# Transformer with linear attention, mixture of experts and six windowed-attention layers

A Trainium2 kernel in raw Bass, and a series of changes to it. Each change is traced through the code, then its result is given.

Activations stay in SBUF as `X` and `H`, with channels on partitions and 4,096 tokens along the free dimension. TensorE, ScalarE, VectorE and GpSimd each run their own program through nine opening phases and then six layers, a layer being windowed attention over 32 tiles of 128 tokens followed by a feed-forward pass over 8 groups of 512. Inside a phase the engines are ordered by step semaphores that start at one, so a wait for `n + 1` means that the previous trip is done and a wait for `n + 2` that this one is. Between phases `end_phase` drains each of the four engines and waits until `s_phase` has all four increments. SBUF is reused across phases by closing one scope of tensors before the next one opens.

## The inputs

The reference program's inputs, by name, type and shape:

~~~text
L0_attn_x: float32 [4, 1024, 128]
L0_attn_qkv_w: float32 [128, 384]
L0_attn_qkv_b: float32 [384]
L0_attn_out_w: float32 [128, 128]
L0_attn_out_b: float32 [128]
L0_attn_norm1_w: float32 [128]
L0_attn_norm2_w: float32 [128]
L0_attn_mlp_w1: float32 [128, 512]
L0_attn_mlp_b1: float32 [512]
L0_attn_mlp_w2: float32 [512, 128]
L0_attn_mlp_b2: float32 [128]
L0_ffn_router_w: float32 [8, 128]
L0_ffn_router_bias: float32 [8]
L0_ffn_sw1: float32 [128, 256]
L0_ffn_sw3: float32 [128, 256]
L0_ffn_sw2: float32 [256, 128]
L0_ffn_ew1: float32 [8, 128, 128]
L0_ffn_ew2: float32 [8, 128, 128]
L0_c: float32 [4, 128]
L0_wmod: float32 [128, 768]
L1_attn_Wq: float32 [128, 128]
L1_attn_Wk: float32 [128, 128]
L1_attn_Wv: float32 [128, 128]
L1_attn_Wo: float32 [128, 128]
L1_attn_Wg: float32 [128, 128]
L1_attn_bg: float32 [128]
L1_ffn_Wqkv: float32 [6, 128, 3072]
L1_ffn_q_scale: float32 [6, 64]
L1_ffn_k_scale: float32 [6, 64]
L1_ffn_Wo: float32 [6, 1024, 128]
L1_ffn_ln_g: float32 [6, 128]
L1_ffn_ln_b: float32 [6, 128]
L1_ffn_W1: float32 [6, 128, 682]
L1_ffn_b1: float32 [6, 682]
L1_ffn_W2: float32 [6, 341, 128]
L1_ffn_b2: float32 [6, 128]
L1_c: float32 [4, 128]
L1_wmod: float32 [128, 768]
~~~

## The kernel

This version passes the check below. Parts that the changes do not touch are left out, as marked.

~~~python
from contextlib import ExitStack
import concourse.bass as bass
from concourse import mybir
F32 = mybir.dt.float32
BF16 = mybir.dt.bfloat16
ALU = mybir.AluOpType
ACT = mybir.ActivationFunctionType
AX = mybir.AxisListType
ds = bass.ds
P = 128
B, L, C = 4, 1024, 128
N = B * L
TPB = L // P
NT = N // P
GW = 512
NG = N // GW
GPB = L // GW
HEADS = 16
HD = C // HEADS
VW = 32
F_MLP = 4 * C // P
EXPERTS = 8
SHARED = 256 // P
DEPTH = 6
DH = 64
INNER = HEADS * DH
PAIRS = HEADS // 2
WIN = 32
NWIN = P // WIN
KEYS = 2 * WIN
HALO = WIN
DIN = int(C * 4 * 2 / 3)
CH = [(0, 128), (128, 128), (256, DIN - 256)]
XSW = HALO + L + 4
QK_SCALE = 8.0
NEG = -3.0e38
VB_W = 2 * DH + 2
def build(nc, a, out):
    ctx = ExitStack()
    with ctx:
        def sb(name, shape, dt=F32, scope=ctx):
            return scope.enter_context(nc.sbuf_tensor(name, shape, dt))
        primed = []
        def sem(name):
            return ctx.enter_context(nc.semaphore(name))
        def step(name):
            primed.append(sem(name))
            return primed[-1]
        X = sb("X", [P, N])
        H = sb("H", [P, N])
        XSA = sb("XSA", [P, B * XSW])
        XSF = sb("XSF", [P, B * XSW])
# ... lines 53 to 134 left out
        sgT = sb("sgT", [EXPERTS, GW], scope=dense)
        combT = sb("combT", [P, GW], scope=dense)
        dense.close()
        early.close()
        late = ExitStack()
        rope = sb("rope", [P, 2, TPB, 2 * DH], scope=late)
        ropel = sb("ropel", [P, 2, TPB, 2 * DH], scope=late)
        wmask = sb("wmask", [P, 2, GW], BF16, scope=late)
        identh = sb("identh", [P, P], BF16, scope=late)
        kbd = sb("kbd", [P, PAIRS, 2, HALO + P], scope=late)
        Vbd = sb("Vbd", [P, NWIN, PAIRS, VB_W], scope=late)
        work = ExitStack()
        xt = sb("xt", [P, HALO + P], scope=work)
        sqk = sb("sqk", [P, 2, INNER], scope=work)
        ss = sb("ss", [P, 2, HEADS], scope=work)
        ssm = sb("ssm", [P, 2, HEADS], scope=work)
        rqk = sb("rqk", [P, 2, HEADS], scope=work)
        qkn = sb("qkn", [P, 2, INNER], scope=work)
        m1 = sb("m1", [P, 2, INNER], scope=work)
        qT = sb("qT", [P, PAIRS, P], scope=work)
        smax = sb("smax", [P, HEADS], scope=work)
        ssub = sb("ssub", [P, INNER], scope=work)
        pE = sb("pE", [P, INNER], scope=work)
        pT = sb("pT", [P, PAIRS, P], scope=work)
        orec = sb("orec", [P, HEADS], scope=work)
        On = sb("On", [P, INNER], scope=work)
        OTs = sb("OTs", [P, PAIRS, P], scope=work)
        m2 = sqk
        rot = m1
        work.close()
        ffn = ExitStack()
        fx = sb("fx", [P, 2, GW], scope=ffn)
        gl = sb("gl", [P, 3, GW], scope=ffn)
        hg = sb("hg", [P, 3, GW], scope=ffn)
        ffn.close()
        late.close()
        PS = ctx.enter_context(nc.psum_tensor("PS", [P, 8, GW], F32))
        s_load = sem("s_load")
        s_load2 = sem("s_load2")
        s_wa = sem("s_wa")
        s_wf = sem("s_wf")
        s_out = sem("s_out")
        s_const = sem("s_const")
        s_phase = sem("s_phase")
        s_silu = sem("s_silu")
        s_modps = sem("s_modps")
        s_mod = sem("s_mod")
        n_mean, n_xc, n_sq, n_var = step("n_mean"), step("n_xc"), step("n_sq"), step("n_var")
        n_ve, n_ln, n_r, n_used, n_out = step("n_ve"), step("n_ln"), step("n_r"), step("n_used"), step("n_out")
        a_ht, a_qk, a_qf, a_kf = step("a_ht"), step("a_qk"), step("a_qf"), step("a_kf")
        a_abs, a_exp, a_ln, a_qsp = sem("a_abs"), step("a_exp"), step("a_ln"), step("a_qsp")
        a_kv, a_ktok, a_v, a_qcs = step("a_kv"), step("a_ktok"), step("a_v"), step("a_qcs")
        a_bd, a_s, a_pm, a_o = step("a_bd"), step("a_s"), step("a_pm"), step("a_o")
        a_oc, a_ot, a_nrm, a_rec = step("a_oc"), step("a_ot"), step("a_nrm"), step("a_rec")
        a_ctx, a_ct, a_st, a_stm = step("a_ctx"), step("a_ct"), step("a_st"), step("a_stm")
        a_state, a_done, a_zero = step("a_state"), step("a_done"), step("a_zero")
        d_wo, d_h, d_up, d_act = step("d_wo"), step("d_h"), step("d_up"), step("d_act")
        d_y, d_h2, d_x = step("d_y"), step("d_h2"), step("d_x")
# ... lines 193 to 230 left out
        def load_attention(sp, l):
            sp.dma_start(Wqkv[:, :], a["Wqkv"][ds(l, 1), :, :].rearrange("o p n -> (o p) n")).then_inc(s_wa, 16)
            sp.dma_start(Wo6[:, :, :], a["Wo"][ds(l, 1), :, :, :].rearrange("o p c n -> (o p) c n")).then_inc(s_wa, 16)
            sp.dma_start(qks[:, :, :], a["qks"][ds(l, 1), :, :].broadcast_to([P, 2, DH])).then_inc(s_wa, 16)
        def load_ffn(sp, l):
            sp.dma_start(W1[:, :], a["W1"][ds(l, 1), :, :].rearrange("o p n -> (o p) n")).then_inc(s_wf, 16)
            sp.dma_start(W2[:, :, :], a["W2"][ds(l, 1), :, :, :].rearrange("o p c n -> (o p) c n")).then_inc(s_wf, 16)
            sp.dma_start(lncol[:, :], a["lncol"][ds(l, 1), :, :].rearrange("o p n -> (o p) n")).then_inc(s_wf, 16)
            sp.dma_start(b1col[:, :], a["b1col"][ds(l, 1), :, :].rearrange("o p n -> (o p) n")).then_inc(s_wf, 16)
            sp.dma_start(b2col[:, :], a["b2col"][ds(l, 1), :, :].rearrange("o p n -> (o p) n")).then_inc(s_wf, 16)
        def settle(eng):
            eng.wait_ge(n_used, 1)
        def end_phase(eng, n):
            settle(eng)
            eng.drain().then_inc(s_phase, 1)
            eng.wait_ge(s_phase, 4 * n + 4)
            settle(eng)
        PH_MOD, PH_PREP0, PH_ATT0, PH_MLP, PH_MOE, PH_PREP1, PH_ATT1, PH_WO1, PH_ZERO = range(9)
        PH_LAYERS = 9
        PH_FIN = PH_LAYERS + 2 * DEPTH
        LN_PREP0, ST_PREP0 = 0, 0
        LN_MLP, ST_MLP = NG, 2 * NG
        LN_MOE, ST_MOE = NG, 3 * NG
        LN_PREP1, ST_PREP1 = 2 * NG, 4 * NG
        LN_WO1, ST_WO1 = 3 * NG, 5 * NG
        LN_FFN, ST_FFN = 4 * NG, 6 * NG
        def mean_pe(pe, src, u, bank):
            pe.wait_ge(n_xc, u + 1)
            pe.matmul(PS[:, bank, :], onesm[:, :], src, start=True, stop=True).then_inc(n_mean, 1)
        def centre_dve(dve, src, u, su, bank):
            dve.wait_ge(n_mean, u + 2)
            dve.wait_ge(n_used, su + 1)
            dve.tensor_tensor(xc[:, :], src, PS[:, bank, :], ALU.subtract).then_inc(n_xc, 1)
        def square_act(act, src, su):
            act.wait_ge(n_var, su + 1)
            act.activation(sq[:, :], src, ACT.Square).then_inc(n_sq, 1)
        def var_pe(pe, su, bank):
            pe.wait_ge(n_sq, su + 2)
            pe.wait_ge(n_ve, su + 1)
            pe.matmul(PS[:, bank, :], onesm[:, :], sq[:, :], start=True, stop=True).then_inc(n_var, 1)
        def eps_dve(dve, su, bank, eps):
            dve.wait_ge(n_var, su + 2)
            dve.wait_ge(n_r, su + 1)
            dve.tensor_scalar(ve[:, :], PS[:, bank, :], eps, None, ALU.add).then_inc(n_ve, 1)
        def rsqrt_act(act, su):
            act.wait_ge(n_ve, su + 2)
            act.wait_ge(n_used, su + 1)
            act.activation(rs[:, :], ve[:, :], ACT.Ln).then_inc(n_ln, 1)
            act.wait_ge(n_ln, su + 2)
            act.activation(rs[:, :], rs[:, :], ACT.Exp, scale=-0.5).then_inc(n_r, 1)
        def affine_dve(dve, dst, u, su, scale, shift):
            dve.wait_ge(n_r, su + 2)
            dve.wait_ge(n_out, u + 1)
            dve.tensor_tensor(xn[:, :], xc[:, :], rs[:, :], ALU.mult).then_inc(n_used, 1)
            dve.wait_ge(n_used, su + 2)
            dve.tensor_scalar(dst, xn[:, :], scale, shift, ALU.mult, ALU.add).then_inc(n_out, 1)
        def group(t, g):
            return t[:, ds(g * GW, GW)]
        def xs_group(t, g, shift=0):
            return (g // GPB) * XSW + (g % GPB) * GW + (HALO + shift)
        def modcol(block, which, g):
            return mod[:, block, which, ds(g // GPB, 1)]
        SHIFT_A, SCALE_A, GATE_A, SHIFT_B, SCALE_B, GATE_B = range(6)
        def la_pe(pe, i, n, cosine):
# ... lines 295 to 311 left out
            for q in range(4):
                mm = pe.matmul(PS[:, 2 + q, :], kf[:, :], Qbd[:, 4 * q:4 * q + 4, :].rearrange("p h t -> p (h t)"),
                               start=True, stop=True)
            mm.then_inc(a_s, 1)
            pe.wait_ge(a_oc, n + 1)
            pe.wait_ge(a_state, n + 1)
# ... lines 318 to 341 left out
        def la_act(act, i, n, cosine):
            act.wait_ge(a_st, n + 1)
            act.activation(ht[:, :], XSF[:, ds(i * P, P)], ACT.Copy).then_inc(a_ht, 1)
            act.wait_ge(a_qk, n + 2)
            if cosine:
# ... lines 347 to 358 left out
                act.activation(spl[:, :, :], spe[:, :, :], ACT.Ln, bias=1.0).then_inc(a_ln, 1)
            act.wait_ge(a_o, n + 2)
            act.wait_ge(a_ot, n + 1)
            act.activation(oT[:, :, :].rearrange("p a t -> p (a t)"), PS[:, 6, :], ACT.Copy).then_inc(a_oc, 1)
            act.wait_ge(a_ct, n + 2)
            dst = XSA if cosine else H
            act.activation(dst[:, ds(i * P, P)], PS[:, 1, 0:P], ACT.Copy).then_inc(a_done, 1)
        def la_pool(pool, i, n, cosine):
            pool.wait_ge(a_qf, n + 2)
            pool.wait_ge(a_s, n + 1)
            settle(pool)
            for h in range(HEADS):
                ins = pool.tensor_scalar(Qbd[:, h, :], qf[:, :], hmask[:, h:h + 1], 1.0, ALU.mult, ALU.mult)
            ins.then_inc(a_bd, 1)
        def la_dve(dve, i, n, cosine):
            kinds = 2 if cosine else 1
            w = HEADS * (HD + 1)
            dve.wait_ge(a_st, n + 1)
            if not cosine:
                dve.wait_ge(a_ln, i + 2)
                dve.wait_ge(a_bd, n + 1)
# ... lines 380 to 400 left out
            ins.then_inc(a_qcs, 1)
            dve.wait_ge(a_s, n + 2)
            dve.tensor_tensor(Pm[:, :, :], PS[:, 2:6, :].rearrange("p b (h t) -> p (b h) t", t=P),
                              cmask[:, 0 if cosine else 1, :].unsqueeze(1).broadcast_to([P, HEADS, P]),
# ... lines 405 to 414 left out
            dve.tensor_scalar(nrm[:, :], o[:, :, HD], 1e-6, None, ALU.add).then_inc(a_nrm, 1)
            dve.wait_ge(a_nrm, n + 2)
            dve.reciprocal(rec[:, :], nrm[:, :]).then_inc(a_rec, 1)
            dve.wait_ge(a_rec, n + 2)
            dve.tensor_tensor(ctxt[:, :].rearrange("p (h d) -> p h d", d=HD), o[:, :, 0:HD],
                              rec[:, :].unsqueeze(2).broadcast_to([P, HEADS, HD]), ALU.mult).then_inc(a_ctx, 1)
        def la_clear(dve, bt, n):
            dve.wait_ge(a_state, n + 1)
            dve.memset(state[:, :, :, :], 0.0).then_inc(a_zero, 1)
            dve.wait_ge(a_zero, bt + 2)
        def mlp_a_pe(pe, g):
            pe.wait_ge(d_h, g + 1)
            pe.matmul(PS[:, 2, :], wo0[:, :], group(XSA, g), start=True, stop=True).then_inc(d_wo, 1)
            var_pe(pe, ST_MLP + g, 1)
        def mlp_b_pe(pe, g):
            pe.wait_ge(n_used, ST_MLP + g + 2)
            for f in range(F_MLP):
                pe.wait_ge(d_act, F_MLP * g + f + 1)
                pe.matmul(PS[:, 3 + f, :], mw1[:, f * P:(f + 1) * P], hin[:, ds(g % 2, 1), :],
                          start=True, stop=True).then_inc(d_up, 1)
            pe.wait_ge(d_h2, g + 1)
            for f in range(F_MLP):
                pe.wait_ge(d_act, F_MLP * g + f + 2)
                mm = pe.matmul(PS[:, 7, :], mw2[:, f, :], hidm[:, f, :], start=(f == 0), stop=(f == F_MLP - 1))
            mm.then_inc(d_y, 1)
        def mlp_a_act(act, g):
            act.wait_ge(d_h, g + 2)
            square_act(act, group(H, g), ST_MLP + g)
            rsqrt_act(act, ST_MLP + g)
        def mlp_b_act(act, g):
            for f in range(F_MLP):
                act.wait_ge(d_up, F_MLP * g + f + 2)
                act.wait_ge(d_y, g + 1)
                act.activation(hidm[:, f, :], PS[:, 3 + f, :], ACT.Gelu_apprx_tanh,
                               bias=cols0[:, 4 + f:5 + f]).then_inc(d_act, 1)
        def mlp_a_dve(dve, g):
            su = ST_MLP + g
            dve.wait_ge(d_wo, g + 2)
            dve.scalar_tensor_tensor(group(H, g), PS[:, 2, :], cols0[:, 0:1], group(H, g), ALU.add, ALU.add).then_inc(d_h, 1)
            eps_dve(dve, su, 1, 1e-6)
            dve.wait_ge(n_r, su + 2)
            dve.wait_ge(d_up, F_MLP * g + 1)
            dve.scalar_tensor_tensor(hin[:, ds(g % 2, 1), :], group(H, g).unsqueeze(1), cols0[:, 2:3],
                                     rs[:, :].unsqueeze(1), ALU.mult, ALU.mult).then_inc(n_used, 1)
        def mlp_b_dve(dve, g):
            dve.wait_ge(d_y, g + 2)
            dve.scalar_tensor_tensor(group(H, g), PS[:, 7, :], cols0[:, 3:4], group(H, g), ALU.add, ALU.add).then_inc(d_h2, 1)
            dve.wait_ge(d_h2, g + 2)
            dve.scalar_tensor_tensor(group(X, g), group(H, g), modcol(0, GATE_A, g), group(X, g),
                                     ALU.mult, ALU.add).then_inc(d_x, 1)
        ITEMS = SHARED + EXPERTS
        def moe_router_pe(pe, g):
            pe.wait_ge(n_out, LN_MOE + g + 2)
            pe.wait_ge(e_cTs, g + 1)
            pe.matmul(PS[0:EXPERTS, 2, :], wr[:, :], hin[:, ds(g % 2, 1), :], start=True, stop=True).then_inc(e_lg, 1)
            pe.wait_ge(e_sg, g + 2)
            settle(pe)
            for t in range(4):
                mm = pe.transpose(PS[:, 2, t * EXPERTS:(t + 1) * EXPERTS], sgT[:, t * P:(t + 1) * P],
                                  ident[0:EXPERTS, 0:EXPERTS])
            mm.then_inc(e_sgt, 1)
        def moe_weights_pe(pe, g):
            pe.wait_ge(e_comb, g + 2)
            for t in range(4):
                mm = pe.transpose(PS[0:EXPERTS, 2, t * P:(t + 1) * P], comb[:, t, :], ident[:, :])
            mm.then_inc(e_cT, 1)
        def moe_up_pe(pe, g, k):
            c = ITEMS * g + k
            pe.wait_ge(e_mul, c)
            if k < SHARED:
                first, second, rhs2 = sw1[:, k * P:(k + 1) * P], sw3[:, k * P:(k + 1) * P], hin[:, ds(g % 2, 1), :]
            else:
                first, second, rhs2 = ew1[:, k - SHARED, :], esel[:, k - SHARED, :], combT[:, :]
            if k == SHARED:
                pe.wait_ge(e_cTs, g + 2)
            pe.matmul(PS[:, 3 + k % 2, :], first, hin[:, ds(g % 2, 1), :], start=True, stop=True)
            pe.matmul(PS[:, 5 + k % 2, :], second, rhs2, start=True, stop=True).then_inc(e_u, 1)
        def moe_down_pe(pe, g, k):
            pe.wait_ge(e_mul, ITEMS * g + k + 2)
            if k == 0:
                pe.wait_ge(e_x, g + 1)
            w = sw2[:, k, :] if k < SHARED else ew2[:, k - SHARED, :]
            pe.matmul(PS[:, 7, :], w, hid2[:, k % 2, :], start=(k == 0), stop=(k == ITEMS - 1)).then_inc(e_down, 1)
        def moe_act(act, g, k):
            c = ITEMS * g + k
            act.wait_ge(e_u, c + 2)
            act.wait_ge(e_mul, c)
            act.activation(hid[:, k % 2, :], PS[:, 3 + k % 2, :], ACT.Silu if k < SHARED else ACT.Gelu).then_inc(e_act, 1)
        def moe_mul_dve(dve, g, k):
            c = ITEMS * g + k
            dve.wait_ge(e_act, c + 2)
            dve.wait_ge(e_down, c)
            dve.tensor_tensor(hid2[:, k % 2, :], hid[:, k % 2, :], PS[:, 5 + k % 2, :], ALU.mult).then_inc(e_mul, 1)
        ROUTE = 12
        def moe_route_dve(dve, g):
            k = [0]
            def link(ins):
                k[0] += 1
                ins.then_inc(e_dve, 1)
                dve.wait_ge(e_dve, ROUTE * g + k[0] + 1)
# ... lines 515 to 532 left out
            link(dve.reciprocal(den[:, 1, :], den[:, 1, :]))
            link(dve.tensor_tensor(den[:, 3, :], den[:, 1, :], den[:, 2, :], ALU.mult))
            dve.tensor_tensor(gsel[:, :, :], ssel[:, :, :], den[:, 3, :].unsqueeze(2).broadcast_to([P, 4, EXPERTS]), ALU.mult)
            link(dve.tensor_tensor(gelse[:, :, :], selm[:, :, :], den[:, 4, :].unsqueeze(2).broadcast_to([P, 4, EXPERTS]), ALU.mult))
            assert k[0] == ROUTE
            dve.tensor_tensor(comb[:, :, :], gsel[:, :, :], gelse[:, :, :], ALU.add).then_inc(e_comb, 1)
            dve.wait_ge(e_cT, g + 2)
            dve.tensor_copy(combT[0:EXPERTS, :], PS[0:EXPERTS, 2, :]).then_inc(e_cTs, 1)
        def xt_pool(pool, i, n):
            pool.wait_ge(t_vb, n + 1)
            off = pool.snap((i // TPB) * XSW + (i % TPB) * P)
            pool.tensor_copy(xt[:, :], XSA[:, ds(off, HALO + P)]).then_inc(t_xt, 1)
        def two_banks(first, width=GW):
            return PS[:, first:first + 2, :].rearrange("p b n -> p (b n)")
        def qk_pe(pe, i, n):
            pe.wait_ge(t_xt, n + 2)
            pe.wait_ge(t_qTc, n + 1)
            for j in range(2):
                mm = pe.matmul(PS[:, j, :], xt[:, HALO:HALO + P], Wqkv[:, j * GW:(j + 1) * GW], start=True, stop=True)
            mm.then_inc(t_q, 1)
            pe.wait_ge(t_kTc, n + 1)
            for j in range(2):
                mm = pe.matmul(PS[:, 2 + j, :], xt[:, HALO:HALO + P], Wqkv[:, INNER + j * GW:INNER + (j + 1) * GW],
                               start=True, stop=True)
            mm.then_inc(t_k, 1)
        def v_pe(pe, i, n):
            pe.wait_ge(t_nq, n + 2)
            for j in range(2):
                mm = pe.matmul(PS[:, j, :], xt[:, HALO:HALO + P], Wqkv[:, 2 * INNER + j * GW:2 * INNER + (j + 1) * GW],
                               start=True, stop=True)
            mm.then_inc(t_va, 1)
            pe.wait_ge(t_nk, n + 2)
            for j in range(2):
                mm = pe.matmul(PS[:, 2 + j, :], xt[:, 0:P], Wqkv[:, 2 * INNER + j * GW:2 * INNER + (j + 1) * GW],
                               start=True, stop=True)
            mm.then_inc(t_vb, 1)
        def eight_transposes(pe, bank, src):
            for j in range(8):
                mm = pe.transpose(PS[:, bank + j // 4, (j % 4) * P:(j % 4 + 1) * P], src(j), ident[:, :])
            return mm
        def pT_pe(pe, i, n):
            pe.wait_ge(t_exp, n + 2)
            pe.wait_ge(t_h, n + 1)
            eight_transposes(pe, 4, lambda j: pE[:, j * P:(j + 1) * P]).then_inc(t_pT, 1)
        OB = [(5, 0), (5, 1), (6, 0), (6, 1), (6, 2), (7, 0), (7, 1), (7, 2)]
        def pv_pe(pe, i, n):
            pe.wait_ge(t_pTc, n + 2)
            pe.wait_ge(t_vac, n + 2)
            pe.wait_ge(t_vbc, n + 2)
            for p in range(PAIRS):
                bank, at = OB[p]
                for w in range(NWIN):
                    mm = pe.matmul(PS[WIN * w:WIN * (w + 1), bank, at * VB_W:(at + 1) * VB_W],
                                   pT[:, p, WIN * w:WIN * (w + 1)], Vbd[:, w, p, :], start=True, stop=True)
            mm.then_inc(t_o, 1)
        def oT_pe(pe, i, n):
            pe.wait_ge(t_on, n + 2)
            eight_transposes(pe, 6, lambda j: On[:, j * P:(j + 1) * P]).then_inc(t_oT, 1)
        def qkT_pe(pe, i, n):
            pe.wait_ge(t_rotq, n + 2)
            pe.wait_ge(t_vac, n + 2)
            eight_transposes(pe, 0, lambda j: rot[:, 0, j * P:(j + 1) * P]).then_inc(t_qT, 1)
            pe.wait_ge(t_rotk, n + 2)
            pe.wait_ge(t_vbc, n + 2)
            eight_transposes(pe, 2, lambda j: rot[:, 1, j * P:(j + 1) * P]).then_inc(t_kT, 1)
        def wo_pe(pe, i, n):
            pe.wait_ge(t_oTc, n + 2)
            pe.wait_ge(t_pTc, n + 2)
            for c in range(PAIRS):
                mm = pe.matmul(PS[:, 4, 0:P], Wo6[:, c, :], OTs[:, c, :], start=(c == 0), stop=(c == PAIRS - 1))
            mm.then_inc(t_y, 1)
# ... lines 604 to 617 left out
        def first_half_pe(pe, i, n):
            qk_pe(pe, i, n)
        def sqq_act(act, i, n):
            act.wait_ge(t_q, n + 2)
            act.wait_ge(t_rotk, n + 1)
            act.wait_ge(t_rotq, n + 1)
            act.activation(sqk[:, 0, :], two_banks(0), ACT.Square).then_inc(t_sqq, 1)
        def sqk_act(act, i, n):
            act.wait_ge(t_k, n + 2)
            act.activation(sqk[:, 1, :], two_banks(2), ACT.Square).then_inc(t_sqk, 1)
        def root_act(act, i, n, k):
            sm, ln, root, used = ((t_smq, t_lnq, t_rq, t_nq), (t_smk, t_lnk, t_rk, t_nk))[k]
            act.wait_ge(sm, n + 2)
            act.wait_ge(used, n + 1)
            act.activation(rqk[:, k, :], ssm[:, k, :], ACT.Ln).then_inc(ln, 1)
            act.wait_ge(ln, n + 2)
            act.activation(rqk[:, k, :], rqk[:, k, :], ACT.Exp, scale=-0.5).then_inc(root, 1)
        def exp_act(act, i, n):
            act.wait_ge(t_sub, n + 2)
            act.wait_ge(t_pT, n + 1)
            act.activation(pE[:, :], ssub[:, :], ACT.Exp).then_inc(t_exp, 1)
        def pTc_act(act, i, n):
            act.wait_ge(t_pT, n + 2)
            act.wait_ge(t_o, n + 1)
            act.activation(pT[:, :, :].rearrange("p c t -> p (c t)"), two_banks(4), ACT.Copy).then_inc(t_pTc, 1)
        def v_windows(act, bank, windows):
            for half, w in enumerate(windows):
                v = PS[64 * half:64 * half + KEYS, bank:bank + 2, :].rearrange("p b (c d) -> p (b c) d", d=2 * DH)
                for hd in range(2):
                    ins = act.activation(Vbd[64 * hd:64 * hd + KEYS, w, :, hd * DH:(hd + 1) * DH],
                                         v[:, :, hd * DH:(hd + 1) * DH], ACT.Copy)
            return ins
        def vc_act(act, i, n):
            act.wait_ge(t_o, n + 1)
            act.wait_ge(t_va, n + 2)
            v_windows(act, 0, (1, 3)).then_inc(t_vac, 1)
            act.wait_ge(t_vb, n + 2)
            v_windows(act, 2, (0, 2)).then_inc(t_vbc, 1)
        def oTc_act(act, i, n):
            act.wait_ge(t_oT, n + 2)
            act.wait_ge(t_y, n + 1)
            act.activation(OTs[:, :, :].rearrange("p c t -> p (c t)"), two_banks(6), ACT.Copy).then_inc(t_oTc, 1)
        def qkTc_act(act, i, n):
            act.wait_ge(t_s, n + 1)
            act.activation(kbd[:, :, :, 0:HALO], kbd[:, :, :, P:P + HALO], ACT.Copy).then_inc(t_halo, 1)
            act.wait_ge(t_qT, n + 2)
            act.activation(qT[:, :, :].rearrange("p c t -> p (c t)"), two_banks(0), ACT.Copy).then_inc(t_qTc, 1)
            act.wait_ge(t_kT, n + 2)
            act.wait_ge(t_halo, n + 2)
# ... lines 667 to 670 left out
        def heads(ap, width):
            return ap.rearrange("p (h d) -> p h d", d=width)
# ... lines 673 to 684 left out
        def softmax_dve(dve, i, n):
            dve.wait_ge(t_s, n + 2)
            dve.tensor_reduce(smax[:, :], heads(two_banks(6), KEYS), AX.X, ALU.max).then_inc(t_max, 1)
            dve.wait_ge(t_max, n + 2)
            dve.wait_ge(t_exp, n + 1)
            dve.tensor_tensor(heads(ssub[:, :], KEYS), heads(two_banks(6), KEYS),
                              smax[:, :].unsqueeze(2).broadcast_to([P, HEADS, KEYS]), ALU.subtract).then_inc(t_sub, 1)
        def red_dve(dve, i, n):
            dve.wait_ge(t_sqq, n + 2)
            dve.wait_ge(t_smq, n + 1)
            dve.tensor_reduce(ss[:, 0, :], heads(sqk[:, 0, :], DH), AX.X, ALU.add).then_inc(t_redq, 1)
            dve.wait_ge(t_sqk, n + 2)
            dve.wait_ge(t_smk, n + 1)
            dve.tensor_reduce(ss[:, 1, :], heads(sqk[:, 1, :], DH), AX.X, ALU.add).then_inc(t_redk, 1)
        def scale_dve(dve, i, n):
            for k, (root, done) in enumerate(((t_rq, t_nq), (t_rk, t_nk))):
                dve.wait_ge(root, n + 2)
                dve.wait_ge(t_m, n + 1)
                dve.tensor_tensor(heads(qkn[:, k, :], DH), heads(two_banks(2 * k), DH),
                                  rqk[:, k, :].unsqueeze(2).broadcast_to([P, HEADS, DH]), ALU.mult).then_inc(done, 1)
        def rotate_dve(dve, i, n):
            dve.wait_ge(t_nk, n + 2)
            dve.wait_ge(t_redk, n + 2)
            dve.wait_ge(t_kT, n + 1)
            T = dve.snap(i % TPB) if not isinstance(i, int) else i % TPB
            half = DH // 2
            def table(c):
                return ropel[:, c, ds(T, 1), :].rearrange("p o (k d) -> p (o k) d", k=2)\
                    .unsqueeze(2)
            full = [P, 2, HEADS, DH]
            part = [P, 2, HEADS, half]
            v = qkn[:, :, :].rearrange("p k (h d) -> p k h d", d=DH)
            w1 = m1[:, :, :].rearrange("p k (h d) -> p k h d", d=DH)
            w2 = m2[:, :, :].rearrange("p k (h d) -> p k h d", d=DH)
            dve.tensor_tensor(w1, v, table(0).broadcast_to(full), ALU.mult)
            dve.tensor_tensor(w2[:, :, :, 0:half], v[:, :, :, half:DH], table(1)[:, :, :, 0:half].broadcast_to(part), ALU.mult)
            dve.tensor_tensor(w2[:, :, :, half:DH], v[:, :, :, 0:half], table(1)[:, :, :, half:DH].broadcast_to(part),
                              ALU.mult).then_inc(t_m, 1)
        def onorm_dve(dve, i, n):
# ... lines 724 to 734 left out
            for p0, cnt, o in spans:
                for s in range(2):
                    ins = dve.tensor_tensor(
                        On[:, :].rearrange("p (c d) -> p c d", d=2 * DH)[:, p0:p0 + cnt, s * DH:(s + 1) * DH],
                        o[:, :, s * DH:(s + 1) * DH],
                        orec[:, :].rearrange("p (c s) -> p c s", s=2)[:, p0:p0 + cnt, s:s + 1].broadcast_to([P, cnt, DH]), ALU.mult)
            ins.then_inc(t_on, 1)
        def resid_dve(dve, i, n):
            dve.wait_ge(t_y, n + 2)
            h = H[:, ds(i * P, P)]
            dve.tensor_tensor(h, h, PS[:, 4, 0:P], ALU.add).then_inc(t_h, 1)
        def floor_pool(pool, i, n):
            for k, (red, sm, ln) in enumerate(((t_redq, t_smq, t_lnq), (t_redk, t_smk, t_lnk))):
                pool.wait_ge(red, n + 2)
                pool.wait_ge(ln, n + 1)
                pool.tensor_scalar(ssm[:, k, :], ss[:, k, :], 1e-24, 1.0 / (QK_SCALE * QK_SCALE) if k == 0 else 1.0,
                                   ALU.max, ALU.mult).then_inc(sm, 1)
        def rotate_pool(pool, i, n):
            pool.wait_ge(t_m, n + 2)
            pool.tensor_tensor(rot[:, 0, :], m1[:, 0, :], m2[:, 0, :], ALU.add).then_inc(t_rotq, 1)
            pool.tensor_tensor(rot[:, 1, :], m1[:, 1, :], m2[:, 1, :], ALU.add).then_inc(t_rotk, 1)
        def shift_copies(pool, dst, off, src, done, n):
            w = src.shape[-1]
            pool.tensor_copy(dst[0:64, ds(off, w)], src[0:64, :])
            pool.tensor_copy(dst[64:128, ds(off + 1, w)], src[64:128, :]).then_inc(done, 1)
            pool.wait_ge(done, n + 2)
        def xs_pool(pool, i, n):
            pool.wait_ge(t_h, n + 2)
            off = pool.snap((i // TPB) * XSW + (i % TPB) * P + HALO) if not isinstance(i, int) else \
                (i // TPB) * XSW + (i % TPB) * P + HALO
            shift_copies(pool, XSF, off, H[:, ds(i * P, P)], t_xs, n)
        def att_pe(pe, i, n, new, old):
            if new:
                qk_pe(pe, i, n)
            if old:
                pT_pe(pe, i - 1, n - 1)
                pv_pe(pe, i - 1, n - 1)
            if new:
                v_pe(pe, i, n)
            if old:
                oT_pe(pe, i - 1, n - 1)
            if new:
                qkT_pe(pe, i, n)
            if old:
                wo_pe(pe, i - 1, n - 1)
            if new:
                s_pe(pe, i, n)
# ... lines 782 to 798 left out
        def att_dve(dve, i, n, new, old):
            if old:
                softmax_dve(dve, i - 1, n - 1)
            if new:
                red_dve(dve, i, n)
                scale_dve(dve, i, n)
                rotate_dve(dve, i, n)
            if old:
                onorm_dve(dve, i - 1, n - 1)
                resid_dve(dve, i - 1, n - 1)
        def att_pool(pool, i, n, new, old):
            if new:
                xt_pool(pool, i, n)
                floor_pool(pool, i, n)
                rotate_pool(pool, i, n)
            if old:
                xs_pool(pool, i - 1, n - 1)
        def tiles(eng, l, body):
            body(eng, 0, l * NT, True, False)
            with eng.Fori(1, NT) as i:
                body(eng, i, l * NT + i, True, True)
            body(eng, NT, l * NT + NT, False, True)
        def ff_mean_pe(pe, g, n):
            mean_pe(pe, XSF[:, ds(xs_group(XSF, g), GW)], LN_FFN + n, 0)
        def ff_up_pe(pe, g, n):
            pe.wait_ge(n_out, LN_FFN + n + 2)
            for c in range(3):
                c0, m = CH[c]
                pe.wait_ge(h_h if c == 0 else h_act, n + 1 if c == 0 else 3 * n + 1)
                pe.matmul(PS[0:m, 2 + c, :], W1[:, DIN + c0:DIN + c0 + m], fx[:, ds(n % 2, 1), :],
                          start=True, stop=True)
                pe.wait_ge(h_hg, 3 * n + 1)
                pe.matmul(PS[0:m, 5 + c, :], W1[:, c0:c0 + m], fx[:, ds(n % 2, 1), :],
                          start=True, stop=True).then_inc(h_u, 1)
        def ff_down_pe(pe, g, n):
            for c in range(3):
                c0, m = CH[c]
                pe.wait_ge(h_hg, 3 * n + c + 2)
                mm = pe.matmul(PS[:, 2, :], W2[0:m, c, :], hg[0:m, c, :], start=(c == 0), stop=(c == 2))
            mm.then_inc(h_y, 1)
        def ff_act(act, g, n):
            for c in range(3):
                c0, m = CH[c]
                act.wait_ge(h_u, 3 * n + c + 2)
                act.wait_ge(h_hg, 3 * n + 1)
                act.activation(gl[0:m, c, :], PS[0:m, 2 + c, :], ACT.Gelu, bias=b1col[0:m, 3 + c:4 + c]).then_inc(h_act, 1)
        def ff_mul_dve(dve, g, n):
            for c in range(3):
                c0, m = CH[c]
                dve.wait_ge(h_act, 3 * n + c + 2)
                dve.wait_ge(h_y, n + 1)
                dve.scalar_tensor_tensor(hg[0:m, c, :], PS[0:m, 5 + c, :], b1col[0:m, c:c + 1], gl[0:m, c, :],
                                         ALU.add, ALU.mult).then_inc(h_hg, 1)
        def ff_h_dve(dve, g, n):
            dve.wait_ge(h_y, n + 2)
            dve.scalar_tensor_tensor(group(H, g), PS[:, 2, :], b2col[:, 0:1], group(H, g), ALU.add, ALU.add).then_inc(h_h, 1)
        def ff_norm_dve(dve, g, n, part):
            u, su = LN_FFN + n, ST_FFN + n
            if part == 0:
                centre_dve(dve, XSF[:, ds(xs_group(XSF, g), GW)], u, su, 0)
            else:
                eps_dve(dve, su, 1, 1e-5)
                dve.wait_ge(h_u, 3 * n + 1)
                affine_dve(dve, fx[:, ds(n % 2, 1), :], u, su, lncol[:, 0:1], lncol[:, 1:2])
        def xs_off(eng, g):
            return xs_group(XSF, g) if isinstance(g, int) else eng.snap(xs_group(XSF, g))
        def ff_pool(pool, g, n):
            pool.wait_ge(h_h, n + 2)
            shift_copies(pool, XSA, xs_off(pool, g), group(H, g), h_xs, n)
        def groups(eng, l, first, body):
            first(eng, 0, l * NG)
            with eng.Fori(0, NG - 1) as g:
                body(eng, g, l * NG + g, True)
            body(eng, NG - 1, l * NG + NG - 1, False)
        def ff_body_pe(pe, g, n, more):
            if more:
                ff_mean_pe(pe, g + 1, n + 1)
            ff_up_pe(pe, g, n)
            if more:
                var_pe(pe, ST_FFN + n + 1, 1)
            ff_down_pe(pe, g, n)
        def ff_first_pe(pe, g, n):
            ff_mean_pe(pe, g, n)
            var_pe(pe, ST_FFN + n, 1)
        def ff_sq_act(act, g, n):
            act.wait_ge(n_xc, LN_FFN + n + 2)
            square_act(act, xc[:, :], ST_FFN + n)
        def ff_first_act(act, g, n):
            ff_sq_act(act, g, n)
            rsqrt_act(act, ST_FFN + n)
        def ff_body_act(act, g, n, more):
            if more:
                ff_sq_act(act, g + 1, n + 1)
            ff_act(act, g, n)
            if more:
                rsqrt_act(act, ST_FFN + n + 1)
        def ff_first_dve(dve, g, n):
            ff_norm_dve(dve, g, n, 0)
            ff_norm_dve(dve, g, n, 1)
        def ff_body_dve(dve, g, n, more):
            if more:
                ff_norm_dve(dve, g + 1, n + 1, 0)
            ff_mul_dve(dve, g, n)
            if more:
                ff_norm_dve(dve, g + 1, n + 1, 1)
            ff_h_dve(dve, g, n)
        block = ctx.enter_context(nc.Block())
        @block.sync
        def _(sp):
# ... lines 908 to 912 left out
            load_ffn(sp, 0)
            sp.wait_ge(s_phase, 4 * (PH_WO1 + 1))
            for dst, src in late_loads:
                sp.dma_start(dst, src).then_inc(s_load2, 16)
            with sp.Fori(1, DEPTH) as l:
                sp.wait_ge(s_phase, 4 * (PH_LAYERS + 2 * l - 1))
                load_attention(sp, l)
                sp.wait_ge(s_phase, 4 * (PH_LAYERS + 2 * l))
                load_ffn(sp, l)
            with sp.Fori(0, NG) as g:
                sp.wait_ge(f_x, g + NG + 2)
                sp.dma_start(out[:, ds(g * GW, GW)], group(X, g)).then_inc(s_out, 16)
            sp.wait_ge(s_out, 16 * NG)
        @block.tensor
        def _(pe):
# ... lines 928 to 961 left out
            with pe.Fori(0, NG) as g:
                mean_pe(pe, group(X, g), LN_PREP1 + g, 0)
                var_pe(pe, ST_PREP1 + g, 1)
                pe.wait_ge(n_out, LN_PREP1 + g + 2)
                pe.wait_ge(g_out, g + 1)
                pe.matmul(PS[:, 2, :], wl1[:, 4, :], group(XSF, g), start=True, stop=True).then_inc(g_ps, 1)
            end_phase(pe, PH_PREP1)
            with pe.Fori(0, NT) as i:
                la_pe(pe, i, i + NT, False)
            end_phase(pe, PH_ATT1)
            with pe.Fori(0, NG) as g:
                pe.wait_ge(f_x, g + 1)
                pe.matmul(PS[:, 2, :], wl1[:, 3, :], group(H, g), start=True, stop=True).then_inc(f_wo, 1)
                pe.wait_ge(f_x, g + 2)
                mean_pe(pe, group(X, g), LN_WO1 + g, 0)
# ... lines 977 to 988 left out
        def _(act):
# ... lines 990 to 992 left out
            with act.Fori(0, NG) as g:
                act.wait_ge(n_xc, LN_PREP0 + g + 2)
                square_act(act, xc[:, :], ST_PREP0 + 2 * g)
                rsqrt_act(act, ST_PREP0 + 2 * g)
                act.wait_ge(n_out, LN_PREP0 + g + 2)
                square_act(act, group(H, g), ST_PREP0 + 2 * g + 1)
                rsqrt_act(act, ST_PREP0 + 2 * g + 1)
# ... lines 1000 to 1009 left out
            with act.Fori(0, NG) as g:
# ... lines 1011 to 1014 left out
                act.wait_ge(e_sgt, g + 1)
                act.activation(sgT[:, :], PS[0:EXPERTS, 2, :], ACT.Sigmoid).then_inc(e_sg, 1)
                for k in range(ITEMS):
                    moe_act(act, g, k)
            end_phase(act, PH_MOE)
            with act.Fori(0, NG) as g:
# ... lines 1021 to 1023 left out
                act.wait_ge(g_ps, g + 2)
                act.activation(group(H, g), PS[:, 2, :], ACT.Sigmoid, bias=bg1[:, 0:1]).then_inc(g_out, 1)
            end_phase(act, PH_PREP1)
            with act.Fori(0, NT) as i:
                la_act(act, i, i + NT, False)
            end_phase(act, PH_ATT1)
            with act.Fori(0, NG) as g:
                act.wait_ge(n_xc, LN_WO1 + g + 2)
                square_act(act, xc[:, :], ST_WO1 + g)
                rsqrt_act(act, ST_WO1 + g)
# ... lines 1034 to 1042 left out
        def _(pool):
            pool.memset(vaug[:, :, :], 0.0).then_inc(s_const, 1)
            pool.wait_ge(s_const, 1)
            pool.memset(vaug[:, :, HD:HD + 1], 1.0).then_inc(s_const, 1)
            end_phase(pool, PH_MOD)
            end_phase(pool, PH_PREP0)
# ... lines 1049 to 1053 left out
            end_phase(pool, PH_MOE)
            pool.memset(vaug[:, :, :], 0.0).then_inc(s_const, 1)
            pool.wait_ge(s_const, 3)
            pool.memset(vaug[:, :, HD:HD + 1], 1.0)
            end_phase(pool, PH_PREP1)
            pool.memset(XSA[:, :], 0.0)
            with pool.Fori(0, NT) as i:
                la_pool(pool, i, i + NT, False)
            end_phase(pool, PH_ATT1)
            pool.memset(XSF[:, :], 0.0).then_inc(s_const, 1)
            pool.wait_ge(s_const, 4)
            with pool.Fori(0, NG) as g:
                pool.wait_ge(n_out, LN_WO1 + g + 2)
                shift_copies(pool, XSA, xs_off(pool, g), group(H, g), f_xs, g)
            end_phase(pool, PH_WO1)
            pool.memset(kbd[:, :, :, :], 0.0)
            pool.memset(Vbd[:, :, :, :], 0.0).then_inc(s_const, 1)
            pool.wait_ge(s_const, 5)
            pool.memset(Vbd[0:64, :, :, 2 * DH:2 * DH + 1], 1.0)
            pool.memset(Vbd[64:128, :, :, 2 * DH + 1:VB_W], 1.0).then_inc(s_const, 1)
            pool.wait_ge(s_const, 6)
            end_phase(pool, PH_ZERO)
            with pool.Fori(0, DEPTH) as l:
                tiles(pool, l, att_pool)
                end_phase(pool, PH_LAYERS + 2 * l)
                with pool.Fori(0, NG) as g:
                    ff_pool(pool, g, l * NG + g)
                end_phase(pool, PH_LAYERS + 2 * l + 1)
        @block.vector
        def _(dve):
# ... lines 1084 to 1106 left out
            with dve.Fori(0, NG) as g:
# ... lines 1108 to 1112 left out
                dve.wait_ge(n_r, su + 3)
                dve.scalar_tensor_tensor(group(XSF, g), group(H, g), cols0[:, 1:2], rs[:, :], ALU.mult, ALU.mult).then_inc(n_used, 1)
            end_phase(dve, PH_PREP0)
            with dve.Fori(0, B) as b:
# ... lines 1117 to 1172 left out
def constants():
# ... lines 1174 to 1180 left out
    k["hm9"] = np.broadcast_to(np.tile(k["hmask"], (1, 2))[:, :, None], (P, 2 * HEADS, HD + 1)).astype(f)
# ... lines 1182 to 1207 left out
    k["wmask"] = np.where(np.tile(m, (1, 1, GW // KEYS)), 0.0, NEG).astype(f).astype(bfloat16)
    return k
def kernel(**inputs):
# ... lines 1211 to 1215 left out
    def lay(v):
        return np.ascontiguousarray(v)
    def col(*vs):
        return lay(np.stack(vs, -1))
# ... lines 1220 to 1257 left out
    aps = {k: nc.dram_tensor(f"in_{k}", v.shape, mb.dt.from_np(v.dtype), kind="ExternalInput").ap() for k, v in arr.items()}
    out = nc.dram_tensor("out_xT", (C, N), F32, kind="ExternalOutput").ap()
# ... lines 1260 to 1263 left out
~~~

## The check

Each version is built for the chip and then run in the instruction-level simulator with its race detector on. The run must end, and the outputs must be finite and agree with the reference within bounds. A version can fail by a data race (a PSUM bank conflict among them), a semaphore race, a deadlock, NaN or inf, wrong values, a read of memory that it has not written, or a refusal by the build. The simulator fills memory that was never written with NaN and refuses most reads of bytes that still belong to an earlier tile.

## Change 1, to the kernel above

~~~diff
--- before.py
+++ after.py
@@ -176,6 +176,7 @@
         s_out = sem("s_out")
         s_const = sem("s_const")
         s_phase = sem("s_phase")
+        s_apart = sem("s_apart")
         s_silu = sem("s_silu")
         s_modps = sem("s_modps")
         s_mod = sem("s_mod")
@@ -238,13 +239,12 @@
             sp.dma_start(lncol[:, :], a["lncol"][ds(l, 1), :, :].rearrange("o p n -> (o p) n")).then_inc(s_wf, 16)
             sp.dma_start(b1col[:, :], a["b1col"][ds(l, 1), :, :].rearrange("o p n -> (o p) n")).then_inc(s_wf, 16)
             sp.dma_start(b2col[:, :], a["b2col"][ds(l, 1), :, :].rearrange("o p n -> (o p) n")).then_inc(s_wf, 16)
-        def settle(eng):
-            eng.wait_ge(n_used, 1)
+        def wait_apart(eng, semaphore, value):
+            eng.wait_ge(semaphore, value)
+            eng.sem_inc(s_apart, 1)
         def end_phase(eng, n):
-            settle(eng)
             eng.drain().then_inc(s_phase, 1)
-            eng.wait_ge(s_phase, 4 * n + 4)
-            settle(eng)
+            wait_apart(eng, s_phase, 4 * n + 4)
         PH_MOD, PH_PREP0, PH_ATT0, PH_MLP, PH_MOE, PH_PREP1, PH_ATT1, PH_WO1, PH_ZERO = range(9)
         PH_LAYERS = 9
         PH_FIN = PH_LAYERS + 2 * DEPTH
@@ -365,8 +365,7 @@
             act.activation(dst[:, ds(i * P, P)], PS[:, 1, 0:P], ACT.Copy).then_inc(a_done, 1)
         def la_pool(pool, i, n, cosine):
             pool.wait_ge(a_qf, n + 2)
-            pool.wait_ge(a_s, n + 1)
-            settle(pool)
+            wait_apart(pool, a_s, n + 1)
             for h in range(HEADS):
                 ins = pool.tensor_scalar(Qbd[:, h, :], qf[:, :], hmask[:, h:h + 1], 1.0, ALU.mult, ALU.mult)
             ins.then_inc(a_bd, 1)
@@ -421,7 +420,7 @@
         def la_clear(dve, bt, n):
             dve.wait_ge(a_state, n + 1)
             dve.memset(state[:, :, :, :], 0.0).then_inc(a_zero, 1)
-            dve.wait_ge(a_zero, bt + 2)
+            wait_apart(dve, a_zero, bt + 2)
         def mlp_a_pe(pe, g):
             pe.wait_ge(d_h, g + 1)
             pe.matmul(PS[:, 2, :], wo0[:, :], group(XSA, g), start=True, stop=True).then_inc(d_wo, 1)
@@ -467,8 +466,7 @@
             pe.wait_ge(n_out, LN_MOE + g + 2)
             pe.wait_ge(e_cTs, g + 1)
             pe.matmul(PS[0:EXPERTS, 2, :], wr[:, :], hin[:, ds(g % 2, 1), :], start=True, stop=True).then_inc(e_lg, 1)
-            pe.wait_ge(e_sg, g + 2)
-            settle(pe)
+            wait_apart(pe, e_sg, g + 2)
             for t in range(4):
                 mm = pe.transpose(PS[:, 2, t * EXPERTS:(t + 1) * EXPERTS], sgT[:, t * P:(t + 1) * P],
                                   ident[0:EXPERTS, 0:EXPERTS])
@@ -539,8 +537,8 @@
             dve.wait_ge(e_cT, g + 2)
             dve.tensor_copy(combT[0:EXPERTS, :], PS[0:EXPERTS, 2, :]).then_inc(e_cTs, 1)
         def xt_pool(pool, i, n):
-            pool.wait_ge(t_vb, n + 1)
             off = pool.snap((i // TPB) * XSW + (i % TPB) * P)
+            wait_apart(pool, t_vb, n + 1)
             pool.tensor_copy(xt[:, :], XSA[:, ds(off, HALO + P)]).then_inc(t_xt, 1)
         def two_banks(first, width=GW):
             return PS[:, first:first + 2, :].rearrange("p b n -> p (b n)")
@@ -703,10 +701,10 @@
                 dve.tensor_tensor(heads(qkn[:, k, :], DH), heads(two_banks(2 * k), DH),
                                   rqk[:, k, :].unsqueeze(2).broadcast_to([P, HEADS, DH]), ALU.mult).then_inc(done, 1)
         def rotate_dve(dve, i, n):
+            T = dve.snap(i % TPB) if not isinstance(i, int) else i % TPB
             dve.wait_ge(t_nk, n + 2)
             dve.wait_ge(t_redk, n + 2)
             dve.wait_ge(t_kT, n + 1)
-            T = dve.snap(i % TPB) if not isinstance(i, int) else i % TPB
             half = DH // 2
             def table(c):
                 return ropel[:, c, ds(T, 1), :].rearrange("p o (k d) -> p (o k) d", k=2)\
@@ -746,7 +744,7 @@
         def floor_pool(pool, i, n):
             for k, (red, sm, ln) in enumerate(((t_redq, t_smq, t_lnq), (t_redk, t_smk, t_lnk))):
                 pool.wait_ge(red, n + 2)
-                pool.wait_ge(ln, n + 1)
+                wait_apart(pool, ln, n + 1)
                 pool.tensor_scalar(ssm[:, k, :], ss[:, k, :], 1e-24, 1.0 / (QK_SCALE * QK_SCALE) if k == 0 else 1.0,
                                    ALU.max, ALU.mult).then_inc(sm, 1)
         def rotate_pool(pool, i, n):
@@ -757,11 +755,11 @@
             w = src.shape[-1]
             pool.tensor_copy(dst[0:64, ds(off, w)], src[0:64, :])
             pool.tensor_copy(dst[64:128, ds(off + 1, w)], src[64:128, :]).then_inc(done, 1)
-            pool.wait_ge(done, n + 2)
+            wait_apart(pool, done, n + 2)
         def xs_pool(pool, i, n):
-            pool.wait_ge(t_h, n + 2)
             off = pool.snap((i // TPB) * XSW + (i % TPB) * P + HALO) if not isinstance(i, int) else \
                 (i // TPB) * XSW + (i % TPB) * P + HALO
+            wait_apart(pool, t_h, n + 2)
             shift_copies(pool, XSF, off, H[:, ds(i * P, P)], t_xs, n)
         def att_pe(pe, i, n, new, old):
             if new:
~~~

The change drops `settle` and adds `wait_apart`, which waits on a semaphore and then increments the new `s_apart`, at chosen sites, and moves some `snap` calls ahead of waits. Two things are to be checked: whether `s_apart` can take increments from several engines with no wait on it, and whether the instruction after each `wait_apart` starts only once the named semaphore has its value.

The diff brings in the name `s_apart`, and two lines use it: its creation and `eng.sem_inc(s_apart, 1)`. No `wait_ge` names it. PE, ACT, DVE and Pool each add 1 in whatever order they arrive, and since no instruction starts on the sum, no order of increments can release anything early.

In `wait_apart`, `eng.wait_ge(semaphore, value)` comes first, with the semaphores and values of the removed lines: `a_s` n + 1, `e_sg` g + 2, `t_vb` n + 1, `done` n + 2, `a_zero` bt + 2, `ln` n + 1, `t_h` n + 2, `s_phase` 4n + 4. The Trainium skill's page "PSUM — Partial Sum Buffer" has semaphore operations run on the sequencer itself, so the increment and the compute instruction behind it both stand after the wait in one stream.

The dropped `settle` asked for `n_used` of 1. `rsqrt_act` at `ST_PREP0` = 0 needs that unit before `affine_dve` can add any, so the unit is there from the start and the wait ordered nothing. The moved `snap` calls read only loop registers.

Verdict: it passes the check.

Result: the version passed the check.

## Change 2, to the kernel above

~~~diff
--- before.py
+++ after.py
@@ -141,33 +141,31 @@
         ropel = sb("ropel", [P, 2, TPB, 2 * DH], scope=late)
         wmask = sb("wmask", [P, 2, GW], BF16, scope=late)
         identh = sb("identh", [P, P], BF16, scope=late)
-        kbd = sb("kbd", [P, PAIRS, 2, HALO + P], scope=late)
-        Vbd = sb("Vbd", [P, NWIN, PAIRS, VB_W], scope=late)
-        work = ExitStack()
-        xt = sb("xt", [P, HALO + P], scope=work)
-        sqk = sb("sqk", [P, 2, INNER], scope=work)
-        ss = sb("ss", [P, 2, HEADS], scope=work)
-        ssm = sb("ssm", [P, 2, HEADS], scope=work)
-        rqk = sb("rqk", [P, 2, HEADS], scope=work)
-        qkn = sb("qkn", [P, 2, INNER], scope=work)
-        m1 = sb("m1", [P, 2, INNER], scope=work)
-        qT = sb("qT", [P, PAIRS, P], scope=work)
-        smax = sb("smax", [P, HEADS], scope=work)
-        ssub = sb("ssub", [P, INNER], scope=work)
-        pE = sb("pE", [P, INNER], scope=work)
-        pT = sb("pT", [P, PAIRS, P], scope=work)
-        orec = sb("orec", [P, HEADS], scope=work)
-        On = sb("On", [P, INNER], scope=work)
-        OTs = sb("OTs", [P, PAIRS, P], scope=work)
+        xt = sb("xt", [P, HALO + P], scope=late)
+        sqk = sb("sqk", [P, 2, INNER], scope=late)
+        ss = sb("ss", [P, 2, HEADS], scope=late)
+        ssm = sb("ssm", [P, 2, HEADS], scope=late)
+        rqk = sb("rqk", [P, 2, HEADS], scope=late)
+        qkn = sb("qkn", [P, 2, INNER], scope=late)
+        m1 = sb("m1", [P, 2, INNER], scope=late)
         m2 = sqk
         rot = m1
-        work.close()
+        qT = sb("qT", [P, PAIRS, P], scope=late)
+        kbd = sb("kbd", [P, PAIRS, 2, HALO + P], scope=late)
+        smax = sb("smax", [P, HEADS], scope=late)
+        ssub = sb("ssub", [P, INNER], scope=late)
+        pE = sb("pE", [P, INNER], scope=late)
+        pT = sb("pT", [P, PAIRS, P], scope=late)
+        Vbd = sb("Vbd", [P, NWIN, PAIRS, VB_W], scope=late)
+        orec = sb("orec", [P, HEADS], scope=late)
+        On = sb("On", [P, INNER], scope=late)
+        OTs = sb("OTs", [P, PAIRS, P], scope=late)
+        late.close()
         ffn = ExitStack()
         fx = sb("fx", [P, 2, GW], scope=ffn)
         gl = sb("gl", [P, 3, GW], scope=ffn)
         hg = sb("hg", [P, 3, GW], scope=ffn)
         ffn.close()
-        late.close()
         PS = ctx.enter_context(nc.psum_tensor("PS", [P, 8, GW], F32))
         s_load = sem("s_load")
         s_load2 = sem("s_load2")
@@ -238,13 +236,9 @@
             sp.dma_start(lncol[:, :], a["lncol"][ds(l, 1), :, :].rearrange("o p n -> (o p) n")).then_inc(s_wf, 16)
             sp.dma_start(b1col[:, :], a["b1col"][ds(l, 1), :, :].rearrange("o p n -> (o p) n")).then_inc(s_wf, 16)
             sp.dma_start(b2col[:, :], a["b2col"][ds(l, 1), :, :].rearrange("o p n -> (o p) n")).then_inc(s_wf, 16)
-        def settle(eng):
-            eng.wait_ge(n_used, 1)
         def end_phase(eng, n):
-            settle(eng)
             eng.drain().then_inc(s_phase, 1)
             eng.wait_ge(s_phase, 4 * n + 4)
-            settle(eng)
         PH_MOD, PH_PREP0, PH_ATT0, PH_MLP, PH_MOE, PH_PREP1, PH_ATT1, PH_WO1, PH_ZERO = range(9)
         PH_LAYERS = 9
         PH_FIN = PH_LAYERS + 2 * DEPTH
@@ -366,7 +360,6 @@
         def la_pool(pool, i, n, cosine):
             pool.wait_ge(a_qf, n + 2)
             pool.wait_ge(a_s, n + 1)
-            settle(pool)
             for h in range(HEADS):
                 ins = pool.tensor_scalar(Qbd[:, h, :], qf[:, :], hmask[:, h:h + 1], 1.0, ALU.mult, ALU.mult)
             ins.then_inc(a_bd, 1)
@@ -468,7 +461,6 @@
             pe.wait_ge(e_cTs, g + 1)
             pe.matmul(PS[0:EXPERTS, 2, :], wr[:, :], hin[:, ds(g % 2, 1), :], start=True, stop=True).then_inc(e_lg, 1)
             pe.wait_ge(e_sg, g + 2)
-            settle(pe)
             for t in range(4):
                 mm = pe.transpose(PS[:, 2, t * EXPERTS:(t + 1) * EXPERTS], sgT[:, t * P:(t + 1) * P],
                                   ident[0:EXPERTS, 0:EXPERTS])
~~~

The change puts the attention buffers into one scope, `late`, in a new order, closes it before `ffn` opens, and removes `settle` with its calls. Two things are to be checked: whether everything in `late` that a later layer reads outlives the writes to `fx`, `gl` and `hg`, and whether `end_phase`, `la_pool` and `moe_router_pe` need only the waits that remain.

`late` opens with `rope`, 2 x 8 x 128 fp32 values or 8,192 bytes per partition, and then `ropel` of the same size. `late.close()` now precedes `ffn = ExitStack()`, so `fx` starts where `rope` did. `fx` takes 4,096 bytes and `gl` and `hg` 6,144 each: 16,384 in all, exactly the two tables.

`rotate_dve` reads `ropel[:, c, ds(T, 1), :]` in all six layers. SP sends `late_loads` once, before `with sp.Fori(1, DEPTH) as l:`; inside the loop `load_attention` brings only `Wqkv`, `Wo6` and `qks`. `qks` is `[P, 2, DH]` with no position axis, so layer 1 can only rebuild `ropel` from `rope` or keep it. Layer 0's feed-forward has put `fx` over the first half of `rope`, and `gl` and `hg` over the rest of both tables.

The second place holds: the removed waits asked for `n_used` of 1, present from the start, and the drain count, `a_qf`, `a_s` and `e_sg` remain. A rebuild in layer 1 reads `rope` and meets bytes of `fx`; a kept `ropel` would hold bytes of `gl` and `hg`. On a chip either gives wrong angles.

Verdict: it reads memory that it has not written, or goes out of bounds.

Result: the version read memory that it had not written, or went out of bounds.

~~~text
RuntimeError: Attempt to read data for sbuf tensor rope (id: 90) accessed memory that's potentially conflicting with
  - fx (line 42, 
~~~

## Change 3, on top of change 1

~~~diff
--- before.py
+++ after.py
@@ -176,7 +176,6 @@
         s_out = sem("s_out")
         s_const = sem("s_const")
         s_phase = sem("s_phase")
-        s_apart = sem("s_apart")
         s_silu = sem("s_silu")
         s_modps = sem("s_modps")
         s_mod = sem("s_mod")
@@ -240,8 +239,9 @@
             sp.dma_start(b1col[:, :], a["b1col"][ds(l, 1), :, :].rearrange("o p n -> (o p) n")).then_inc(s_wf, 16)
             sp.dma_start(b2col[:, :], a["b2col"][ds(l, 1), :, :].rearrange("o p n -> (o p) n")).then_inc(s_wf, 16)
         def wait_apart(eng, semaphore, value):
+            value = value if isinstance(value, int) else eng.snap(value)
+            eng.wait_ge(n_used, 1)
             eng.wait_ge(semaphore, value)
-            eng.sem_inc(s_apart, 1)
         def end_phase(eng, n):
             eng.drain().then_inc(s_phase, 1)
             wait_apart(eng, s_phase, 4 * n + 4)
@@ -861,8 +861,9 @@
         def xs_off(eng, g):
             return xs_group(XSF, g) if isinstance(g, int) else eng.snap(xs_group(XSF, g))
         def ff_pool(pool, g, n):
-            pool.wait_ge(h_h, n + 2)
-            shift_copies(pool, XSA, xs_off(pool, g), group(H, g), h_xs, n)
+            off = xs_off(pool, g)
+            wait_apart(pool, h_h, n + 2)
+            shift_copies(pool, XSA, off, group(H, g), h_xs, n)
         def groups(eng, l, first, body):
             first(eng, 0, l * NG)
             with eng.Fori(0, NG - 1) as g:
@@ -1061,8 +1062,9 @@
             pool.memset(XSF[:, :], 0.0).then_inc(s_const, 1)
             pool.wait_ge(s_const, 4)
             with pool.Fori(0, NG) as g:
-                pool.wait_ge(n_out, LN_WO1 + g + 2)
-                shift_copies(pool, XSA, xs_off(pool, g), group(H, g), f_xs, g)
+                off = xs_off(pool, g)
+                wait_apart(pool, n_out, LN_WO1 + g + 2)
+                shift_copies(pool, XSA, off, group(H, g), f_xs, g)
             end_phase(pool, PH_WO1)
             pool.memset(kbd[:, :, :, :], 0.0)
             pool.memset(Vbd[:, :, :, :], 0.0).then_inc(s_const, 1)
~~~

The change removes `s_apart`, makes `wait_apart` snap its value and wait on `n_used` before the named semaphore, and uses it in `ff_pool` and the `PH_WO1` Pool loop. Two things are to be checked: whether `n_used` reaches 1 for every `wait_apart` without depending on that wait, and whether each snapped value and `off` is that of the current loop pass.

`n_used` is made by `step`, which puts it in `primed`. `rsqrt_act` at `ST_PREP0` = 0 waits for `n_used` of 1, while the first increment in `affine_dve` waits for the `n_r` that `rsqrt_act` gives, so one unit exists before that pair. The kernel at the top holds each of the four engines on the same value in `settle`, ahead of its `PH_MOD` drain, so the unit precedes every phase end. No printed line lowers it. The added wait is met at every site and leans on none of them.

`eng.snap(value)` is called where `wait_apart` is called, inside the `Fori` bodies, so it is evaluated in each pass from that pass's `l`, `b`, `i` or `g`. The wait that uses it stands in the same pass, before the loop register moves on. `off = xs_off(pool, g)` also depends on `g` alone and serves both copies of its pass.

The named wait stands last, so `h_h` n + 2 and `n_out` 24 + g + 2 still hold back the copies. The memset of `XSF` keeps its increment and the wait for `s_const` of 4.

Verdict: it passes the check.

Result: the version passed the check.
